# A change to a kernel

A Trainium2 kernel in raw Bass. Each change is traced through the code before it is run; then its result is given, and at the end why.

## The inputs

The reference program's inputs, by name, type and shape:

~~~text
L0_attn_x: float32 [16, 512, 128]
L0_attn_Wq: float32 [128, 128]
L0_attn_bq: float32 [128]
L0_attn_Wkd: float32 [128, 64]
L0_attn_bkd: float32 [64]
L0_attn_Wku: float32 [32, 256]
L0_attn_bku: float32 [256]
L0_attn_Wo: float32 [128, 128]
L0_attn_bo: float32 [128]
L0_ffn_w_gate: int32 [384, 128]
L0_ffn_w_up: int32 [384, 128]
L0_ffn_w_down: int32 [128, 384]
L1_attn_w_qkv: float32 [128, 384]
L1_attn_w_out: float32 [128, 128]
L1_attn_b_out: float32 [128]
L1_ffn_W_up: float32 [64, 1024]
L1_ffn_A_up: float32 [64, 64, 32]
L1_ffn_B_up: float32 [64, 64, 32]
L1_ffn_scale_up: float32 [1]
L1_ffn_bias_up: float32 [4096]
L1_ffn_W_down: float32 [64, 4096]
L1_ffn_A_down: float32 [64, 32, 64]
L1_ffn_B_down: float32 [64, 32, 64]
L1_ffn_scale_down: float32 [1]
L1_ffn_bias_down: float32 [1024]
~~~

## The kernel

This version passes the check below. Parts that the changes do not touch are left out, as marked.

~~~python
from contextlib import ExitStack
import numpy as np
import concourse.bass as bass
from concourse import mybir
F32 = mybir.dt.float32
BF16 = mybir.dt.bfloat16
I32 = mybir.dt.int32
U32 = mybir.dt.uint32
ALU = mybir.AluOpType
ACT = mybir.ActivationFunctionType
AX = mybir.AxisListType
P = 128
D = 128
RUN = 64
TOK = P * RUN
CH = 4
# ... lines 17 to 22 left out
class Stage:
# ... lines 24 to 31 left out
    def sb(self, name, shape, dt=F32):
        return self.stack.enter_context(self.nc.sbuf_tensor(f"{self.name}_{name}", shape, dt))
    def ps(self, name, shape, dt=F32):
        return self.stack.enter_context(self.nc.psum_tensor(f"{self.name}_{name}", shape, dt))
# ... lines 36 to 42 left out
def chained(eng, sem):
    n = [0]
    def link(ins):
        n[0] += 1
        ins.then_inc(sem, 1)
        eng.wait_ge(sem, n[0])
    return link
def pass_waits(eng, sem):
    eng.sem_inc(sem, 1)
def setup(nc, keep, a):
    with Stage(nc, "setup") as st:
# ... lines 54 to 56 left out
        loaded_x, loaded_w, zeroed, made = (st.sem(n) for n in ("loaded_x", "loaded_w", "zeroed", "made"))
# ... lines 58 to 76 left out
        def _(pool):
            nc.gpsimd.memset(keep["ident"][:, :], 0.0).then_inc(zeroed, 1)
            nc.gpsimd.memset(keep["half_neg"][:, :], -0.5).then_inc(zeroed, 1)
            pool.wait_ge(zeroed, 2)
# ... lines 81 to 100 left out
def layer_norm_stats(nc, keep, name):
    x, mean, rstd = keep["x"], keep["mean"], keep["rstd"]
    with Stage(nc, name) as st:
# ... lines 104 to 108 left out
        def _(dve):
# ... lines 110 to 124 left out
            nc.vector.tensor_tensor(var[:, :], var[:, :], diff[:, :], ALU.add).then_inc(var_ready, 1)
# ... lines 126 to 134 left out
def ffn(nc, keep, name):
    x, ident = keep["x"], keep["ident"]
    with Stage(nc, name) as st:
        xn = [st.sb(f"xn{k}", [P, CH, D]) for k in range(2)]
        xnT = [st.sb(f"xnT{k}", [P, CH * P]) for k in range(2)]
# ... lines 140 to 144 left out
        xn_ready, turned, xnT_ready, gated = (st.sem(n) for n in ("xn_ready", "turned", "xnT_ready", "gated"))
# ... lines 146 to 148 left out
        def _(dve):
            def norm(c, k, ring=True):
# ... lines 151 to 154 left out
                ins.then_inc(xn_ready, 1)
# ... lines 156 to 162 left out
            def add(c):
                dve.wait_ge(down_ready, c + 1)
                xs = x[:, bass.ds(c * CH, CH), :]
                nc.vector.scalar_tensor_tensor(out=xs, in0=down_ps[:, :, :], scalar=0.5, in1=xs,
                                               op0=ALU.mult, op1=ALU.add).then_inc(added, 1)
# ... lines 168 to 188 left out
        def _(pe):
            def turn(c, k, ring=True):
                pe.wait_ge(xn_ready, c + 1)
# ... lines 192 to 233 left out
        def _(act):
            def copy_turned(c, k, ring=True):
# ... lines 236 to 238 left out
                nc.scalar.copy(xnT[k][:, :], turn_ps[:, :, :].rearrange("p a b -> p (a b)")).then_inc(xnT_ready, 1)
# ... lines 240 to 267 left out
def mla_project(nc, keep, a, st0, name):
    x, ident = keep["x"], keep["ident"]
    xnT, q_dram, k_dram, v_dram = st0
    with Stage(nc, name + "t") as st:
        xn = [st.sb(f"xn{k}", [P, CH, D]) for k in range(2)]
        turn_ps = [st.ps(f"turn{k}", [P, CH, P]) for k in range(2)]
        xn_ready, turned, copied = (st.sem(n) for n in ("xn_ready", "turned", "copied"))
# ... lines 275 to 277 left out
        def _(dve):
            def norm(c, k, ring=True):
# ... lines 280 to 283 left out
                ins.then_inc(xn_ready, 1)
# ... lines 285 to 290 left out
        def _(pe):
            def turn(c, k, ring=True):
                pe.wait_ge(xn_ready, c + 1)
# ... lines 294 to 312 left out
    with Stage(nc, name + "p") as st:
# ... lines 314 to 331 left out
        def batches(eng, one, n=BATCH // 2):
# ... lines 333 to 338 left out
        def _(sp):
# ... lines 340 to 347 left out
            def store(b, k, first):
# ... lines 349 to 354 left out
                sp.dma_start(v_dram[:, bass.ds(b * NKB, NKB), :], v_sb[k][:, :, :]).then_inc(v_stored[k], 16)
# ... lines 356 to 427 left out
        def _(pe):
            pe.wait_ge(wloaded, 96)
            pe.wait_ge(cleared, 3)
            def product(b, k, first):
# ... lines 432 to 441 left out
                nc.tensor.matmul(k_ps[:, :], wku[:, 0:D], lat[k][:, :], start=True, stop=True).then_inc(k_mm, 1)
# ... lines 443 to 457 left out
def mla_attend(nc, keep, a, st0, name):
    ident, identb = keep["ident"], keep["identb"]
    xnT, q_dram, k_dram, v_dram = st0
    with Stage(nc, name) as st:
# ... lines 462 to 485 left out
        keys_ready, v_ready, x_biased = st.sem("keys_ready"), st.sem("v_ready"), st.sem("x_biased")
        score_mm, exp_done, max_mm, max_done = (st.sem(n) for n in ("score_mm", "exp_done", "max_mm", "max_done"))
        values_mm, raw_ready, raw_turned, tok_ready = (st.sem(n) for n in ("values_mm", "raw_ready", "raw_turned", "tok_ready"))
        link_sem, mstack_ready, m_turned, m_ready = (st.sem(n) for n in ("link", "mstack_ready", "m_turned", "m_ready"))
# ... lines 490 to 494 left out
        def steps(eng, one):
# ... lines 496 to 505 left out
        def _(sp):
            sp.wait_ge(cleared, 4)
            def load(i, k):
# ... lines 509 to 520 left out
                if g == 2:
                    if there(i, k - 8):
                        sp.wait_ge(v_ready, 2 * i + par - 1)
                        pass_waits(sp, sp_passed)
# ... lines 525 to 528 left out
        def _(act):
# ... lines 530 to 540 left out
            def copy_batch(i, k):
                if k % 4 == 1 and there(i, k - 2):
                    b = 2 * i + (k - 2) // 4
                    act.wait_ge(all_turned, b + 1)
                    nc.scalar.copy(xnT[:, bass.ds(b * SEQ, SEQ)], misc_ps[:, :]).then_inc(batch_done, 1)
# ... lines 546 to 571 left out
        def _(dve):
# ... lines 573 to 589 left out
            def split_max(i, k):
# ... lines 591 to 593 left out
                top, rest, parts = mx[k % 2], mrest[k % 2], mstack[k % 2]
# ... lines 595 to 600 left out
                linked(1, nc.vector.tensor_scalar(parts[:, :, :, 0], top[:, :, :], -1.0, None, ALU.mult))
                linked(2, nc.vector.scalar_tensor_tensor(out=rest[:, :, :], in0=top[:, :, :], scalar=-1.0,
                                                         in1=parts[:, :, :, 0], op0=ALU.mult, op1=ALU.subtract))
                linked(3, nc.vector.tensor_copy(parts[:, :, :, 1], rest[:, :, :]))
                linked(4, nc.vector.tensor_tensor(rest[:, :, :], rest[:, :, :], parts[:, :, :, 1], ALU.subtract))
                nc.vector.tensor_copy(parts[:, :, :, 2], rest[:, :, :]).then_inc(mstack_ready, 1)
# ... lines 607 to 624 left out
            steps(dve, step)
        @block.gpsimd
        def _(pool):
# ... lines 628 to 645 left out
            def keys(i, k):
# ... lines 647 to 650 left out
                if there(i, k - 8):
                    pool.wait_ge(score_mm, (s - 7) * NEX)
                    pass_waits(pool, pool_passed)
# ... lines 654 to 658 left out
                if g == 2:
                    pool.wait_ge(v_loaded[par], 16 * (i + 1))
                    if there(i, k - 8):
                        pool.wait_ge(values_mm, 8 * i + 4 * par - 4)
                        pass_waits(pool, pool_passed)
# ... lines 664 to 667 left out
            steps(pool, keys)
            pool.wait_ge(bo_loaded, 16)
            nc.gpsimd.tensor_tensor(keep["x"][:, :, :], keep["x"][:, :, :],
                                    bo[:, :].unsqueeze(1).broadcast_to([P, RUN, D]), ALU.add).then_inc(x_biased, 1)
            pool.wait_ge(x_biased, 1)
        @block.tensor
        def _(pe):
# ... lines 675 to 744 left out
            def turn_raw(i, k):
                if there(i, k - 1):
# ... lines 747 to 750 left out
                    elif k % 4 == 1 and there(i, k - 2):
                        pe.wait_ge(batch_done, 2 * i + (k - 2) // 4 + 1)
                    elif there(i, k - 2):
# ... lines 754 to 783 left out
            steps(pe, step)
def mla_output(nc, keep, a, st0, name):
    x, outT = keep["x"], st0[0]
    with Stage(nc, name) as st:
        wo = st.sb("wo", [P, D])
        out_ps = [st.ps(f"out{k}", [P, CH, D]) for k in range(4)]
# ... lines 790 to 805 left out
        def _(dve):
            for c in range(NCH):
                dve.wait_ge(projected, c + 1)
                xs = x[:, c * CH:(c + 1) * CH, :]
                nc.vector.tensor_tensor(xs, xs, out_ps[c % 4][:, :, :], ALU.add).then_inc(added, 1)
            dve.wait_ge(added, NCH)
def mla(nc, keep, a, name):
    with ExitStack() as ctx:
        xnT = ctx.enter_context(nc.sbuf_tensor(f"{name}_xnT", [P, TOK], F32))
        q_dram = nc.dram_tensor(f"{name}_q", [NPAIR, ROWS, TOK], BF16, kind="Internal").ap()
        k_dram = nc.dram_tensor(f"{name}_k", [NPAIR, ROWS, TOK], BF16, kind="Internal").ap()
        v_dram = nc.dram_tensor(f"{name}_v", [P, BATCH * NKB, D], F32, kind="Internal").ap()
        st0 = (xnT, q_dram, k_dram, v_dram)
# ... lines 819 to 822 left out
TOKS = 8
NS = RUN // TOKS
UI, UO = 32, 64
TAB = UI * UO
HALF = P // 2
MOE_TABLES = ("A_up", "B_up", "A_down", "B_down")
def moe_tables(nc, keep, a, tab, name):
    ident = keep["ident"]
    with Stage(nc, name) as st:
# ... lines 832 to 834 left out
        router_up, router_down = st.sb("router_up", [E, TOKS, P]), st.sb("router_down", [E, UI, 2, UO])
        bias_rows = st.sb("bias_rows", [UO, 2, UO])
        turn_ps = [st.ps(f"turn{k}", [P, TOKS, E]) for k in range(2)]
        loaded, loaded_r = [st.sem(f"loaded{k}") for k in range(2)], st.sem("loaded_r")
        link_sem, split_done, turned, copied = st.sem("link"), st.sem("split_done"), st.sem("turned"), st.sem("copied")
        zeroed, scaled, consts = st.sem("zeroed"), st.sem("scaled"), st.sem("consts")
        block = st.block()
        @block.sync
        def _(sp):
            sp.dma_start(router_up[:, :, :], a["L1_ffn_W_up"].rearrange("e (t d) -> e t d", t=TOKS)).then_inc(loaded_r, 16)
# ... lines 845 to 848 left out
            sp.dma_start(tab["bias_down"][:, :], a["L1_ffn_bias_down"].partition_broadcast(P)).then_inc(loaded_r, 16)
            sp.dma_start(tab["scale_up"][:, :], a["L1_ffn_scale_up"].partition_broadcast(P)).then_inc(loaded_r, 16)
            sp.dma_start(tab["scale_down"][:, :], a["L1_ffn_scale_down"].partition_broadcast(P)).then_inc(loaded_r, 16)
        @block.scalar
        def _(act):
# ... lines 854 to 859 left out
            for n in range(6):
                act.wait_ge(turned, n + 1)
                if n == 0:
                    out, src = tab["router_upT"][:, :, :], turn_ps[0][:, :, :]
                elif n == 1:
                    out, src = tab["bias_upT"][:, :], turn_ps[1][:, 0, :]
                else:
                    out, src = tab["router_downT"][:, (n - 2) * TOKS:(n - 1) * TOKS, :], turn_ps[n % 2][:, :, :]
# ... lines 868 to 870 left out
        def _(pe):
            pe.wait_ge(loaded_r, 8 * 16)
            for t in range(TOKS):
# ... lines 874 to 877 left out
            for n in range(4):
                pe.wait_ge(copied, n + 1)
                for t in range(TOKS):
                    mm = nc.tensor.transpose(turn_ps[n % 2][:, t, :], router_down[:, n * TOKS + t, :, :].rearrange("e h p -> e (h p)"),
# ... lines 882 to 884 left out
        def _(pool):
            nc.gpsimd.iota(tab["expert_no"][:, :, :], pattern=[[0, 2], [1, E]], base=0, channel_multiplier=0,
                           allow_small_or_imprecise_dtypes=True).then_inc(consts, 1)
            for n in ("spread", "pick_half", "pick0", "pick1"):
                nc.gpsimd.memset(tab[n][:, :], 0.0).then_inc(zeroed, 1)
            nc.gpsimd.memset(tab["euler"][:, :], float(np.e)).then_inc(zeroed, 1)
            pool.wait_ge(zeroed, 5)
            for b in range(2):
                nc.gpsimd.affine_select(out=tab["spread"][:, :], in_=tab["spread"][:, :], compare_op=ALU.not_equal,
# ... lines 894 to 897 left out
        def _(dve):
            link = chained(dve, link_sem)
            dve.wait_ge(zeroed, 5)
            for h in range(2):
                rows = slice(h * HALF, (h + 1) * HALF)
                link(nc.vector.memset(tab["pick_half"][rows, rows], 1.0))
                link(nc.vector.memset(tab["pick0"][rows, h * HALF:h * HALF + 32], 1.0))
                link(nc.vector.memset(tab["pick1"][rows, h * HALF + 32:(h + 1) * HALF], 1.0))
            dve.wait_ge(loaded_r, 8 * 16)
            link(nc.vector.tensor_scalar(tab["bias_down"][:, :], tab["bias_down"][:, :], 0.5, None, ALU.mult))
            link(nc.vector.tensor_scalar(tab["scale_down"][:, :], tab["scale_down"][:, :], 0.5, None, ALU.mult))
            for n, w in enumerate(MOE_TABLES):
                dve.wait_ge(loaded[n % 2], 32 * (n // 2 + 1))
                r, left, mid = raw[n % 2], rest[n % 2], second[n % 2]
                two, third = tab[w], tab[w + "3"]
# ... lines 913 to 915 left out
                link(nc.vector.tensor_copy(two[HALF:P, :], mid[HALF:P, :]))
                link(nc.vector.tensor_tensor(left[0:HALF, :], left[0:HALF, :], mid[0:HALF, :], ALU.subtract))
                link(nc.vector.memset(third[HALF:P, :], 0.0))
                link(nc.vector.tensor_copy(third[0:HALF, :], left[0:HALF, :]))
                dve.sem_inc(split_done, 1)
def moe(nc, keep, tab, name):
    x, ident, identb = keep["x"], keep["ident"], keep["identb"]
# ... lines 923 to 936 stand in the diff
        prob = st.sb("prob", [P, 2])
        onehot = [st.sb(f"onehot{k}", [P, 2 * E], BF16) for k in range(2)]
        spreadp = st.sb("spreadp", [P, 2, HALF])
        ohTu = st.sb("ohTu", [P, 2, 2, 2, 32], BF16)
        ohTd = st.sb("ohTd", [P, 2, P], BF16)
        probu, probd = st.sb("probu", [P, HALF]), st.sb("probd", [P, 2, HALF])
        gat_ps = [st.ps(f"gat{k}", [P, 512]) for k in range(2)]
        z_ps = [st.ps(f"z{k}", [P, 8, UO]) for k in range(2)]
        y_ps = st.ps("y", [P, 32, 32])
        misc = [st.ps(f"misc{k}", [P, 512]) for k in range(2)]
# ... lines 947 to 953 stand in the diff
        h_ps = [y_flat[:, b * 512:(b + 1) * 512].rearrange("p (n o) -> p n o", n=8) for b in range(2)]
# ... lines 955 to 963 stand in the diff
            return not isinstance(s, int) or 0 <= s + d < NS
        def before(s, j, up):
            if not isinstance(s, int) or 0 < s < NS:
                return 2 * up * s - up + j
            return j if s == 0 else 2 * up * NS - 2 * up + j
        def uses(s, j):
            if isinstance(s, int) and s == -1:
                return j - 2
            return 5 * s + 1 + j - (3 if isinstance(s, int) and s == NS else 0)
        def routing(s, down):
            if isinstance(s, int) and s == -1:
                return 0
            if isinstance(s, int) and s == NS:
                return 2 * NS - 1
            return 2 * s + (0 if down else 1)
        @block.tensor
        def _(pe):
            def gather(s, j):
                if j < 16:
                    m, w, q = j // 8, "BA"[j // 4 % 2], j % 4
                    if j % 4 == 0 and m == 0:
                        pe.wait_ge(S["free0"], uses(s - 1, 4) + 1)
                else:
                    w, m, q = "BA"[(j - 16) // 8], (j - 16) // 4 % 2, j % 4
                    if j == 16:
                        pe.wait_ge(S["free0"], uses(s, 1) + 1)
                n = before(s, j, 16)
                if j >= 2 or not isinstance(s, int) or s > 0:
                    pe.wait_ge(S["gat_read"], n - 1)
                out = gat_ps[j % 2]
                if j < 16:
                    lhs = ohTu[:, m, :, :, :].rearrange("e h k n -> e (h k n)")
                    for c, t in enumerate((w + "_up", w + "_up3")):
                        mm = nc.tensor.matmul(out[:, :], lhs, tab[t][:, q * 512:(q + 1) * 512], start=(c == 0), stop=(c == 1))
                else:
                    k, half = q // 2, q % 2
                    for c, t in enumerate((w + "_down", w + "_down3")):
                        cols = tab[t][:, :].rearrange("e (p b j) -> e p b j", b=2, j=32)
                        for h in range(2):
                            for b in range(2):
                                n0 = 64 * h + 32 * m
                                mm = nc.tensor.matmul(out[64 * h + 32 * b:64 * h + 32 * b + 32, :],
                                                      ohTd[:, k, n0:n0 + 32], cols[:, half * 16:half * 16 + 16, b, :],
                                                      start=(c == 0), stop=(c == 1))
                mm.then_inc(S["gat_mm"], 1)
            def z_free(s, j):
                if j % 8 >= 2 or not isinstance(s, int) or s > 0:
                    pe.wait_ge(S["z_read"], before(s, j, 8) - 1)
# ... lines 1012 to 1026 stand in the diff
                    pe.wait_ge(S["gat_read"], before(s, 8 * m + 8, 16))
                    pe.wait_ge(S["z_read"], before(s, 4 * m + 4, 8))
                if m == 0 and u < 2:
                    if not isinstance(s, int) or s > 1:
                        pe.wait_ge(S["y_read"], s - 1)
                if 4 * m + u >= 2 or not isinstance(s, int) or s > 0:
                    pe.wait_ge(S["h_raw"], 8 * s + 4 * m + u - 1)
                pass_waits(pe, S["pe_passed"])
                for n in range(8 * u, 8 * u + 8):
                    for h in range(2):
                        rows = slice(64 * h, 64 * h + 64)
                        mm = nc.tensor.matmul(h_ps[u % 2][rows, n % 8, :], Zu[rows, n, :], Au[rows, n, :],
                                              start=True, stop=True)
                mm.then_inc(S["h_mm"], 1)
            def down_right(s, m, u, k):
                if u == 0:
                    pe.wait_ge(S["gat_read"], before(s, 20 + 4 * m, 16))
                    pe.wait_ge(S["h_ready"], 8 * s)
                z_free(s, 8 + 4 * m + u)
                pass_waits(pe, S["pe_passed"])
                for n in range(8 * u, 8 * u + 8):
                    for h in range(2):
                        rows = slice(64 * h, 64 * h + 64)
# ... lines 1050 to 1085 stand in the diff
                pe.wait_ge(S["free1"], n)
                nc.tensor.matmul(misc[1][:, 0:E], lgT[:, :], tab["spread"][:, :], start=True, stop=True).then_inc(S["logits"], 1)
            def choices(s, down):
                pe.wait_ge(S["one_ready"], routing(s, down) + 1)
                pe.wait_ge(S["free0"], uses(s, 1 if down else 4))
                for k in range(2):
                    mm = nc.tensor.transpose(misc[0][:, :].bitcast(BF16)[:, k * P:(k + 1) * P], onehot[k][:, :], identb[:, :])
                mm.then_inc(S["oh_turned"], 1)
                pe.wait_ge(S["probs_ready"], routing(s, down) + 1)
                pe.wait_ge(S["free1"], uses(s, 1 if down else 4))
                if down:
                    mm = nc.tensor.matmul(misc[1][:, 0:P], tab["pick_half"][:, :], spreadp[:, :, :].rearrange("p k c -> p (k c)"),
                                          start=True, stop=True)
                else:
                    for k in range(2):
                        mm = nc.tensor.matmul(misc[1][:, 0:HALF], tab[f"pick{k}"][:, :], spreadp[:, k, :],
                                              start=(k == 0), stop=(k == 1))
                mm.then_inc(S["spread_mm"], 1)
            def turn_x(s):
                pe.wait_ge(S["xn_ready"], s + 2)
                for b in range(2):
                    if not (isinstance(s, int) and s == -1):
                        pe.wait_ge(S[f"free{b}"], uses(s, 2))
                    for t in range(4):
                        mm = nc.tensor.transpose(misc[b][:, t * P:(t + 1) * P], xn[:, 4 * b + t, :], ident[:, :])
# ... lines 1111 to 1127 stand in the diff
                    for u in range(4):
                        up_left(s, 0, u)
                        gather(s, 8 + u)
                    for u in range(4):
                        up_right(s, 1, u)
                        gather(s, 12 + u)
                if nxt:
                    turn_x(s)
                for u in range(4):
                    if up:
                        up_left(s, 1, u)
                    if down:
                        gather(s, 16 + u)
                if nxt:
                    router(s, False)
                if down:
                    for u in range(4):
                        down_right(s, 0, u, 1 - k)
                        gather(s, 20 + u)
                if nxt:
                    logits(s, False)
                if down:
                    for u in range(4):
                        down_right(s, 1, u, 1 - k)
                        gather(s, 24 + u)
                if nxt:
                    choices(s, False)
# ... lines 1155 to 1161 stand in the diff
            def norm(s):
                if not (isinstance(s, int) and s == -1):
                    dve.wait_ge(S["turned_x"], 2 * s + 2)
                for t in range(TOKS):
                    ins = normalize(nc, keep, xn[:, t, :], s * TOKS + TOKS + t)
                ins.then_inc(S["xn_ready"], 1)
# ... lines 1168 to 1176 stand in the diff
                dve.wait_ge(S["gat_mm"], before(s, j, 16) + 1)
                src = gat_ps[j % 2][:, :].rearrange("n (c j) -> n c j", j=32)
                if j < 16:
                    q, dst = j % 4, (Bu, Au)[j // 4 % 2]
                    out = dst[:, :, q * 16:q * 16 + 16].rearrange("j n c -> j c n")
                else:
                    t, m, q = (j - 16) // 8, (j - 16) // 4 % 2, j % 4
                    if j % 8 == 0 and not (isinstance(s, int) and s == 1):
                        dve.wait_ge(S["y_mm"], s - 1)
                    dst = (Bd, Ad)[t]
                    out = dst[:, m, :, q // 2, q % 2 * 16:q % 2 * 16 + 16].rearrange("j n c -> j c n")
                nc.vector.transpose(out, src).then_inc(S["gat_read"], 1)
            def weigh_up(s, m, u):
                dve.wait_ge(S["z_mm"], before(s, 4 * m + u, 8) + 1)
                if u == 0 and m == 0:
                    dve.wait_ge(S["free1"], uses(s - 1, 4) + 1)
                c = 32 * m + 8 * u
                nc.vector.tensor_tensor(Zu[:, 8 * u:8 * u + 8, :], z_ps[u % 2][:, :, :],
                                        probu[:, c:c + 8].unsqueeze(2).broadcast_to([P, 8, UO]), ALU.mult)\
                  .then_inc(S["z_read"], 1)
            def bias_up(s, m, u, k):
                dve.wait_ge(S["h_mm"], 8 * s + 4 * m + u + 1)
                if m == 0 and u == 0 and (not isinstance(s, int) or s > 1):
                    dve.wait_ge(S["hR_ready"], s - 1)
                nc.vector.scalar_tensor_tensor(out=hT[k][:, m, 8 * u:8 * u + 8, :], in0=h_ps[u % 2], scalar=tab["scale_up"][:, 0:1],
                                               in1=tab["bias_upT"][:, :].unsqueeze(1).broadcast_to([P, 8, UO]),
                                               op0=ALU.mult, op1=ALU.add).then_inc(S["h_raw"], 1)
            def weigh_down(s, m, u):
                dve.wait_ge(S["z_mm"], before(s, 8 + 4 * m + u, 8) + 1)
                if m == 0 and u == 0:
                    dve.wait_ge(S["free1"], uses(s, 1) + 1)
                c = 32 * m + 8 * u
                nc.vector.tensor_tensor(Bd[:, m, 8 * u:8 * u + 8, :, :],
                                        z_ps[u % 2][:, :, :].rearrange("p n (k c) -> p n k c", k=2),
                                        probd[:, :, c:c + 8].rearrange("p k n -> p n k").unsqueeze(3)
                                        .broadcast_to([P, 8, 2, 32]), ALU.mult).then_inc(S["z_read"], 1)
            def route(s, down):
# ... lines 1214 to 1218 left out
                dve.wait_ge(S["logits"], r + 1)
                nc.vector.tensor_copy(lg[:, :], misc[1][:, 0:E]).then_inc(S["free1"], 1)
                dve.wait_ge(S["free1"], uses(s, 0 if down else 3) + 1)
                pass_waits(dve, S["dve_passed"])
# ... lines 1223 to 1229 left out
                for k in range(2):
                    ins = nc.vector.tensor_scalar(onehot[k][:, :], tab["expert_no"][:, :, :].rearrange("p a e -> p (a e)"),
                                                  chosen[:, k:k + 1], None, ALU.is_equal)
                ins.then_inc(S["one_ready"], 1)
                dve.wait_ge(S["pow_done"], r + 1)
                link(4, nc.vector.tensor_scalar(den[:, :], ratio[:, :], 1.0, None, ALU.add))
                link(5, nc.vector.reciprocal(prob[:, 0:1], den[:, :]))
                link(6, nc.vector.tensor_tensor(prob[:, 1:2], ratio[:, :], prob[:, 0:1], ALU.mult))
# ... lines 1238 to 1267 stand in the diff
                    for u in range(4):
                        weigh_up(s, 1, u)
                        placed(s, 12 + u)
                for u in range(4):
                    if up:
                        bias_up(s, 1, u, k)
                    if down:
                        placed(s, 16 + u)
                for u in range(4):
                    if down:
# ... lines 1278 to 1301 stand in the diff
                        pool.wait_ge(S["pow_in"], r + 1)
                        nc.gpsimd.tensor_tensor(ratio[:, :], tab["euler"][:, :], gap[:, :], ALU.pow).then_inc(S["pow_done"], 1)
            turns(pool, turn)
        @block.scalar
        def _(act):
            def copy_logits(s, down):
                act.wait_ge(S["log_mm"], routing(s, down) + 1)
                if not (isinstance(s, int) and s == -1):
                    act.wait_ge(S["logits"], routing(s, down))
                nc.scalar.copy(lgT[:, :], misc[0][:, 0:P]).then_inc(S["free0"], 1)
            def copy_choices(s, down):
# ... lines 1313 to 1315 left out
                if down:
                    nc.scalar.copy(ohTd[:, :, :], turned.rearrange("e (k n) -> e k n", k=2)).then_inc(S["free0"], 1)
                else:
                    if has(s, 0):
                        act.wait_ge(S["gat_mm"], before(s, 16, 16))
# ... lines 1321 to 1323 left out
                    ins.then_inc(S["free0"], 1)
                act.wait_ge(S["spread_mm"], r + 1)
                if down:
                    nc.scalar.copy(probd[:, :, :], misc[1][:, 0:P].rearrange("p (k c) -> p k c", k=2)).then_inc(S["free1"], 1)
                else:
                    if has(s, 0):
                        act.wait_ge(S["z_read"], before(s, 8, 8))
                    nc.scalar.copy(probu[:, :], misc[1][:, 0:HALF]).then_inc(S["free1"], 1)
            def gelu(s, m, u, k):
                act.wait_ge(S["h_raw"], 8 * s + 4 * m + u + 1)
# ... lines 1334 to 1339 stand in the diff
                      .then_inc(S[f"free{b}"], 1)
            def for_router(s, k):
                act.wait_ge(S["h_ready"], 8 * s + 8)
                if has(s, -1):
                    act.wait_ge(S["log_mm"], routing(s, True) + 1)
                for h in range(2):
                    for o in range(2):
# ... lines 1347 to 1349 left out
                ins.then_inc(S["hR_ready"], 1)
            def turn(s, k):
                up, down, nxt = has(s, 0), has(s, -1), has(s, 1)
# ... lines 1353 to 1355 left out
                if up:
                    for u in range(4):
                        gelu(s, 0, u, k)
                if nxt:
                    copy_turned(s)
                if up:
                    for u in range(4):
                        gelu(s, 1, u, k)
                if nxt:
                    copy_logits(s, False)
                if up:
                    for_router(s, k)
                if nxt:
                    copy_choices(s, False)
            turns(act, turn)
WR = 8
WCH = RUN // WR
WKEYS = 6
WSCALE = D ** -0.5
def window(nc, keep, a, name):
    x, ident = keep["x"], keep["ident"]
    with Stage(nc, name) as st:
        wqkv, wo = st.sb("wqkv", [P, 3, D]), st.sb("wo", [P, D])
        bias = st.sb("bias", [P, D])
        inner = [st.sb(n, [P, 1]) for n in ("has_before", "has_after")]
        count = [st.sb(n, [P, 1]) for n in ("count_first", "count_last")]
        xn = st.sb("xn", [P, WR, D])
        xnT = st.sb("xnT", [P, WR, P])
        haloT = st.sb("haloT", [P, 4, P + 2])
        q = [st.sb(f"q{k}", [P, WR + 2, D]) for k in range(2)]
        kk = [st.sb(f"k{k}", [P, WR + 4, D]) for k in range(2)]
        vv = [st.sb(f"v{k}", [P, WR + 4, D]) for k in range(2)]
        k_end, v_end = st.sb("k_end", [P, 2, D]), st.sb("v_end", [P, 2, D])
        prod = [st.sb(f"prod{o}", [P, WR, D]) for o in range(WKEYS)]
# ... lines 1390 to 1394 left out
        weighed = [st.sb(f"weighed{j}", [P, WR, D]) for j in range(3)]
        oT = st.sb("oT", [P, WR, P])
        bank = [st.ps(f"bank{j}", [P, 4, D]) for j in range(4)]
        oT_ps = [st.ps(f"oT{b}", [P, 4, P]) for b in range(2)]
        out_ps = st.ps("out", [P, WR, D])
        names = ("loaded", "zeroed", "masks", "xn_ready", "filled", "moved", "carried", "prod_ready", "reduced", "link",
                 "dif_ready", "exp_done", "masked", "weighed", "accumulated", "oT_moved", "projected", "biased",
                 "added")
        S = {n: st.sem(n) for n in names}
        block = st.block()
        def turns(eng, one):
            one(-1, 1)
            one(0, 0)
            one(1, 1)
            with eng.Fori(0, WCH // 2 - 2) as i:
                one(i * 2 + 2, 0)
                one(i * 2 + 3, 1)
            one(WCH - 2, 0)
            one(WCH - 1, 1)
            one(WCH, 0)
# ... lines 1415 to 1418 left out
        def rows(c):
# ... lines 1420 to 1430 left out
        def _(pe):
# ... lines 1432 to 1436 left out
            def halo():
                pe.wait_ge(S["xn_ready"], 1)
# ... lines 1439 to 1442 left out
                pe.wait_ge(S["zeroed"], 2)
# ... lines 1444 to 1449 left out
            def turn_chunk(c):
                pe.wait_ge(S["xn_ready"], c + 2)
# ... lines 1452 to 1456 left out
            def project(c):
                pe.wait_ge(S["moved"], fill(c, 1) + 1)
                for w in range(3):
                    for b in range(2):
                        into = take(c, 2 + 2 * w + b)
                        for t in range(4):
                            mm = nc.tensor.matmul(into[:, t, :], xnT[:, 4 * b + t, :], wqkv[:, w, :], start=True, stop=True)
                        mm.then_inc(S["filled"], 1)
            def accumulate(c):
                t0, t1 = rows(c)
# ... lines 1467 to 1475 left out
            def output(c):
                t0, t1 = rows(c)
# ... lines 1478 to 1494 left out
        def _(act):
# ... lines 1496 to 1499 left out
            def halo():
                act.wait_ge(S["zeroed"], 1)
# ... lines 1502 to 1515 left out
            def move_chunk(c, k):
                for b in range(2):
                    move(c, b, xnT[:, 4 * b:4 * b + 4, :])
                for w, (dst, at) in enumerate(((q, 2), (kk, 4), (vv, 4))):
                    for b in range(2):
                        move(c, 2 + 2 * w + b, dst[k][:, at + 4 * b:at + 4 * b + 4, :])
            def attend(c):
                t0, t1 = rows(c)
                lanes = slice(t0 * HEADS, t1 * HEADS)
# ... lines 1525 to 1536 left out
            def turn(c, k):
# ... lines 1538 to 1543 left out
                elif c + 1 == WCH:
# ... lines 1545 to 1550 left out
        def _(pool):
            nc.gpsimd.memset(haloT[:, :, 0:1], 0.0).then_inc(S["zeroed"], 1)
            nc.gpsimd.memset(haloT[:, :, P + 1:P + 2], 0.0).then_inc(S["zeroed"], 1)
            def turn(c, k):
                if isinstance(c, int) and c == -1:
                    return
                t0, t1 = rows(c)
# ... lines 1558 to 1564 left out
                for o in range(WKEYS):
                    if not first(c):
                        pool.wait_ge(S["reduced"], WKEYS * c - WKEYS + o + 1)
                    keys = kk[k][:, t0 + o:t0 + o + 2 * pairs - 1:2, :].unsqueeze(2).broadcast_to([P, pairs, 2, D])
# ... lines 1569 to 1573 left out
        def _(dve):
            def edges():
                for n, at in enumerate((0, 7)):
                    nc.vector.tensor_reduce(inner[n][:, :], ident[:, at:P:8], AX.X, ALU.add).then_inc(S["masks"], 1)
                    dve.wait_ge(S["masks"], 3 * n + 1)
                    nc.vector.tensor_scalar(count[n][:, :], inner[n][:, :], -1.0, 2.0, ALU.mult, ALU.add).then_inc(S["masks"], 1)
                    nc.vector.tensor_scalar(inner[n][:, :], inner[n][:, :], -1.0, 1.0, ALU.mult, ALU.add).then_inc(S["masks"], 1)
                    dve.wait_ge(S["masks"], 3 * n + 3)
            def norm(c):
# ... lines 1583 to 1588 left out
                ins.then_inc(S["xn_ready"], 1)
            def scores(c):
                t0, t1 = rows(c)
                for o in range(WKEYS):
                    dve.wait_ge(S["prod_ready"], WKEYS * c + o + 1)
                    nc.vector.tensor_reduce(sc[:, o, t0 * HEADS:t1 * HEADS],
                                            prod[o][:, t0:t1, :].rearrange("p t (h e) -> p (t h) e", e=HD), AX.X, ALU.add)\
                      .then_inc(S["reduced"], 1)
            def probabilities(c, between):
                t0, t1 = rows(c)
                at, n = slice(t0 * HEADS, t1 * HEADS), (t1 - t0) * HEADS
# ... lines 1600 to 1611 left out
                link(3, nc.vector.tensor_tensor(half_sum[:, :, :, at], pr[:, :, 0:2, at], pr[:, :, 2:4, at], ALU.add))
                link(4, nc.vector.tensor_tensor(den[:, :, at], half_sum[:, :, 0, at], half_sum[:, :, 1, at], ALU.add))
                link(5, nc.vector.reciprocal(den[:, :, at], den[:, :, at]))
                if first(c) or last(c):
                    w, edge = (0, slice(2 * HEADS, 4 * HEADS)) if first(c) else (1, slice(0, 2 * HEADS))
# ... lines 1617 to 1622 left out
                link(8, nc.vector.tensor_tensor(pr[:, 0, 2:4, at], pr[:, 0, 2:4, at], pr[:, 1, 0:2, at], ALU.add))
            def weigh(c, k):
                t0, t1 = rows(c)
# ... lines 1626 to 1639 left out
            def add_bias(c):
                t0, t1 = rows(c)
                parts = [(t0, t1, 2.0)]
                if first(c):
                    parts = [(2, 4, count[0][:, 0:1]), (4, WR, 2.0)]
                if last(c):
                    parts = [(0, 2, count[1][:, 0:1])]
                for s0, s1, times in parts:
                    xs = x[:, bass.ds(c * WR - 2 + s0, s1 - s0), :]
                    ins = nc.vector.scalar_tensor_tensor(out=xs, in0=bias[:, :].unsqueeze(1).broadcast_to([P, s1 - s0, D]),
                                                         scalar=times, in1=xs, op0=ALU.mult, op1=ALU.add)
                ins.then_inc(S["biased"], 1)
            def add(c):
                t0, t1 = rows(c)
                dve.wait_ge(S["biased"], c + 1)
                dve.wait_ge(S["projected"], c + 1)
                xs = x[:, bass.ds(c * WR - 2 + t0, t1 - t0), :]
                nc.vector.tensor_tensor(xs, xs, out_ps[:, t0:t1, :], ALU.add).then_inc(S["added"], 1)
# ... lines 1658 to 1660 left out
            ins.then_inc(S["xn_ready"], 1)
            dve.wait_ge(S["loaded"], 48)
            def turn(c, k):
                if not isinstance(c, int) or c + 1 < WCH:
                    norm(c + 1)
                if not isinstance(c, int) or c >= 0:
                    scores(c)
                    def between():
                        add_bias(c)
                        if not first(c):
                            add(c - 1)
# ... lines 1672 to 1684 left out
def macaron(nc, a, out, stages=range(6)):
    def allocate(ctx, shapes):
        return {n: ctx.enter_context(nc.sbuf_tensor(n, shape, dt)) for n, (shape, dt) in shapes.items()}
    Stage.used = []
    with ExitStack() as ctx:
# ... lines 1690 to 1705 left out
        tab = allocate(ctx, {
# ... lines 1707 to 1741 left out
~~~

## The check

Each version is built for the chip and then run in the instruction-level simulator with its race detector on. The run must end, and the outputs must be finite and agree with the reference within bounds. A version can fail by a data race, a semaphore race, a deadlock, NaN or inf, wrong values, a read of memory that it has not written, or a refusal by the build. The simulator fills memory that was never written with NaN and refuses most reads of bytes that still belong to an earlier tile.

## Change 1, to the kernel above

~~~diff
--- before.py
+++ after.py
@@ -923,14 +923,14 @@
     with Stage(nc, name) as st:
         xn = st.sb("xn", [P, TOKS, D])
         xnT = st.sb("xnT", [P, TOKS, P])
-        xsT = st.sb("xsT", [P, 2, 32, UI])
+        xsT = st.sb("xsT", [P, 32, 2, UI])
         Bu, Au = st.sb("Bu", [P, 32, UO]), st.sb("Au", [P, 32, UO])
         Zu = st.sb("Zu", [P, 32, UO])
         hT = [st.sb(f"hT{k}", [P, 2, 32, UO]) for k in range(2)]
         hR = st.sb("hR", [P, UI, P])
         Bd = st.sb("Bd", [P, 2, 32, 2, 32])
         Ad = st.sb("Ad", [P, 2, 32, 2, 32])
-        ytok = Zu[:, :, :].rearrange("p n o -> p (n o)")[:, 0:TOKS * D]
+        ytok = xnT[:, :, :].rearrange("p t n -> p (t n)")
         lgT = st.sb("lgT", [P, P])
         lg, top, topi = st.sb("lg", [P, E]), st.sb("top", [P, 8]), st.sb("topi", [P, 8], U32)
         chosen, gap, ratio, den = st.sb("chosen", [P, 2]), st.sb("gap", [P, 1]), st.sb("ratio", [P, 1]), st.sb("den", [P, 1])
@@ -947,7 +947,7 @@
         names = ("xn_ready", "turned_x", "log_mm", "logits", "one_ready", "pow_in", "pow_done",
                  "probs_ready", "oh_turned", "spread_mm", "free0", "free1", "gat_mm",
                  "gat_read", "z_mm", "z_read", "h_mm", "h_raw", "h_ready", "hR_ready", "pe_passed", "dve_passed",
-                 "xsT_ready", "y_mm", "y_read", "x_done", "link")
+                 "xsT_ready", "y_mm", "y_read", "x_done", "link", "zeroed", "x_biased")
         S = {n: st.sem(n) for n in names}
         block = st.block()
         y_flat = y_ps[:, :, :].rearrange("p a b -> p (a b)")
@@ -955,9 +955,11 @@
         def turns(eng, one):
             one(-1, 1)
             one(0, 0)
-            with eng.Fori(0, NS // 2 - 1) as i:
-                one(i * 2 + 1, 1)
+            one(1, 1)
+            with eng.Fori(0, NS // 2 - 2) as i:
                 one(i * 2 + 2, 0)
+                one(i * 2 + 3, 1)
+            one(NS - 2, 0)
             one(NS - 1, 1)
             one(NS, 0)
         def has(s, d):
@@ -1012,15 +1014,14 @@
             def up_right(s, m, u):
                 if u == 0:
                     pe.wait_ge(S["gat_read"], before(s, 8 * m + 4, 16))
-                    if m == 0:
-                        pe.wait_ge(S["xsT_ready"], (s + 1) * 8)
+                    pe.wait_ge(S["xsT_ready"], 8 * s + 4 * m + 4)
                 z_free(s, 4 * m + u)
                 pass_waits(pe, S["pe_passed"])
                 for n in range(8 * u, 8 * u + 8):
-                    for q in range(4):
-                        rows = slice(32 * q, 32 * q + 32)
-                        mm = nc.tensor.matmul(z_ps[u % 2][rows, n % 8, :], xsT[rows, m, n, :], Bu[rows, n, :],
-                                              start=True, stop=True)
+                    for h in range(2):
+                        rows = slice(64 * h, 64 * h + 64)
+                        mm = nc.tensor.matmul(z_ps[u % 2][rows, n % 8, :], xsT[rows, n, :, :].rearrange("p k i -> p (k i)"),
+                                              Bu[rows, n, :], start=True, stop=True)
                 mm.then_inc(S["z_mm"], 1)
             def up_left(s, m, u):
                 if u == 0:
@@ -1050,36 +1051,40 @@
                         mm = nc.tensor.matmul(z_ps[u % 2][rows, n % 8, :], hT[k][rows, m, n, :],
                                               Bd[rows, m, n, :, :].rearrange("p k c -> p (k c)"), start=True, stop=True)
                 mm.then_inc(S["z_mm"], 1)
-            def down_left(s):
-                pe.wait_ge(S["gat_read"], before(s, 32, 16))
-                pe.wait_ge(S["z_read"], before(s, 16, 8))
-                if has(s, 0):
-                    pe.wait_ge(S["h_raw"], 8 * s + 8)
-                pass_waits(pe, S["pe_passed"])
-                for n in range(32):
+            def down_left(s, u):
+                if u == 0:
+                    pe.wait_ge(S["gat_read"], before(s, 32, 16))
+                    pe.wait_ge(S["z_read"], before(s, 16, 8))
+                    if has(s, 0):
+                        pe.wait_ge(S["h_raw"], 8 * s + 8)
+                    pass_waits(pe, S["pe_passed"])
+                for n in range(8 * u, 8 * u + 8):
                     for h in range(2):
                         for m in range(2):
                             rows, g = slice(64 * h, 64 * h + 64), 2 * h + m
                             for k in range(2):
                                 mm = nc.tensor.matmul(y_ps[32 * g:32 * g + 32, n, :], Ad[rows, m, n, k, :],
                                                       Bd[rows, m, n, k, :], start=(k == 0), stop=(k == 1))
-                mm.then_inc(S["y_mm"], 1)
-            def router(s, down):
-                use = 0 if down else 3
-                if down:
-                    pe.wait_ge(S["hR_ready"], s)
-                else:
-                    for b in range(2):
-                        pe.wait_ge(S[f"free{b}"], uses(s, 2) + 1)
-                pe.wait_ge(S["free0"], uses(s, use))
-                for t in range(UI if down else TOKS):
+                if u == 3:
+                    mm.then_inc(S["y_mm"], 1)
+            def router(s, down, u=0, parts=1):
+                use, steps = (0, UI) if down else (3, TOKS)
+                if u == 0:
+                    if down:
+                        pe.wait_ge(S["hR_ready"], s)
+                    else:
+                        for b in range(2):
+                            pe.wait_ge(S[f"free{b}"], uses(s, 2) + 1)
+                    pe.wait_ge(S["free0"], uses(s, use))
+                for t in range(u * steps // parts, (u + 1) * steps // parts):
                     half = slice(64 * (t % 2), 64 * (t % 2) + 64)
                     if down:
                         lhs, rhs = tab["router_downT"][:, t, :], hR[:, t, :]
                     else:
                         lhs, rhs = tab["router_upT"][:, t, :], xnT[:, t, :]
                     mm = nc.tensor.matmul(misc[0][half, 0:P], lhs, rhs, start=(t < 2), stop=(t >= (UI if down else TOKS) - 2))
-                mm.then_inc(S["log_mm"], 1)
+                if u == parts - 1:
+                    mm.then_inc(S["log_mm"], 1)
             def logits(s, down):
                 n = uses(s, 0 if down else 3)
                 pe.wait_ge(S["free0"], n + 1)
@@ -1111,17 +1116,14 @@
                     mm.then_inc(S["turned_x"], 1)
             def turn(s, k):
                 up, down, nxt = has(s, 0), has(s, -1), has(s, 1)
-                if down:
-                    router(s, True)
-                if up:
-                    for u in range(4):
-                        gather(s, u)
-                if down:
-                    logits(s, True)
                 if up:
                     for u in range(4):
                         up_right(s, 0, u)
                         gather(s, 4 + u)
+                        if down and u == 1:
+                            logits(s, True)
+                elif down:
+                    logits(s, True)
                 if down:
                     choices(s, True)
                 if up:
@@ -1155,7 +1157,13 @@
                 if down:
                     for u in range(4):
                         gather(s, 28 + u)
-                    down_left(s)
+                for u in range(4):
+                    if down:
+                        down_left(s, u)
+                    if up:
+                        router(s + 1, True, u, 4)
+                    if nxt:
+                        gather(s + 1, u)
             turns(pe, turn)
         @block.vector
         def _(dve):
@@ -1168,9 +1176,9 @@
             def square(s, u):
                 m, h, k = u // 4, u // 2 % 2, u % 2
                 if u == 0:
-                    dve.wait_ge(S["xn_ready"], s + 2)
+                    dve.wait_ge(S["xn_ready"], s + 1)
                 src, dst = 64 * h + 32 * m, 64 * h + 32 * k
-                nc.vector.transpose(xsT[dst:dst + 32, m, :, :].rearrange("j n i -> j i n"),
+                nc.vector.transpose(xsT[dst:dst + 32, :, k, :].rearrange("j n i -> j i n"),
                                     xn[src:src + 32, :, :].rearrange("n t (c j) -> n (t c) j", j=32))\
                   .then_inc(S["xsT_ready"], 1)
             def placed(s, j):
@@ -1238,30 +1246,37 @@
                 link(7, nc.vector.tensor_scalar(spreadp[:, 0, :], tab["spread"][:, :], prob[:, 0:1], None, ALU.mult))
                 nc.vector.tensor_scalar(spreadp[:, 1, :], tab["spread"][:, :], prob[:, 1:2], None, ALU.mult)\
                   .then_inc(S["probs_ready"], 1)
-            def add(s):
+            def turn_back(s):
                 dve.wait_ge(S["y_mm"], s)
                 nc.vector.transpose(ytok.rearrange("n (o p) -> n p o", p=32),
                                     y_ps[:, :, :].rearrange("o n p -> o p n")).then_inc(S["y_read"], 1)
+            def add(s):
                 dve.wait_ge(S["y_read"], s)
+                dve.wait_ge(S["x_biased"], s)
                 xs = x[:, bass.ds(s * TOKS - TOKS, TOKS), :].rearrange("p t d -> p (t d)")
                 nc.vector.scalar_tensor_tensor(out=xs, in0=ytok, scalar=tab["scale_down"][:, 0:1], in1=xs,
                                                op0=ALU.mult, op1=ALU.add).then_inc(S["x_done"], 1)
-                dve.wait_ge(S["x_done"], 2 * s - 1)
-                nc.vector.tensor_tensor(xs, xs, tab["bias_down"][:, :], ALU.add).then_inc(S["x_done"], 1)
             def turn(s, k):
-                up, down, nxt = has(s, 0), has(s, -1), has(s, 1)
+                up, down, nxt, ended = has(s, 0), has(s, -1), has(s, 1), has(s, -2)
                 if up:
                     for u in range(4):
-                        placed(s, u)
+                        weigh_up(s, 0, u)
+                        placed(s, 4 + u)
+                        if ended and u == 1:
+                            turn_back(s - 1)
+                elif ended:
+                    turn_back(s - 1)
                 if down:
                     route(s, True)
                 if up:
                     for u in range(4):
-                        weigh_up(s, 0, u)
-                        placed(s, 4 + u)
-                    for u in range(4):
                         bias_up(s, 0, u, k)
                         placed(s, 8 + u)
+                        square(s, 4 + u)
+                        if ended and u == 1:
+                            add(s - 1)
+                elif ended:
+                    add(s - 1)
                 if nxt:
                     norm(s)
                 if up:
@@ -1278,24 +1293,31 @@
                         weigh_down(s, 0, u)
                         placed(s, 20 + u)
                     if nxt:
-                        square(s, u)
+                        square(s + 1, u)
                 if nxt:
                     route(s, False)
-                for u in range(4):
-                    if down:
+                if down:
+                    for u in range(4):
                         weigh_down(s, 1, u)
                         placed(s, 24 + u)
-                    if nxt:
-                        square(s, 4 + u)
-                if down:
                     for u in range(4):
                         placed(s, 28 + u)
-                    add(s)
+                if nxt:
+                    for u in range(4):
+                        placed(s + 1, u)
+            nc.vector.memset(xsT[:, :, :, :], 0.0).then_inc(S["zeroed"], 1)
+            dve.wait_ge(S["zeroed"], 1)
             turns(dve, turn)
-            dve.wait_ge(S["x_done"], 2 * NS)
+            turn_back(NS)
+            add(NS)
+            dve.wait_ge(S["x_done"], NS)
         @block.gpsimd
         def _(pool):
             def turn(s, k):
+                if has(s, 0):
+                    pool.wait_ge(S["xn_ready"], s + 1)
+                    xs = x[:, bass.ds(s * TOKS, TOKS), :].rearrange("p t d -> p (t d)")
+                    nc.gpsimd.tensor_tensor(xs, xs, tab["bias_down"][:, :], ALU.add).then_inc(S["x_biased"], 1)
                 for down in (True, False):
                     if has(s, -1 if down else 1):
                         r = routing(s, down)
@@ -1334,6 +1356,8 @@
                 hs = hT[k][:, m, 8 * u:8 * u + 8, :]
                 nc.scalar.activation(hs, hs, ACT.Gelu).then_inc(S["h_ready"], 1)
             def copy_turned(s):
+                if has(s, -2):
+                    act.wait_ge(S["x_done"], s - 1)
                 for b in range(2):
                     act.wait_ge(S["turned_x"], 2 * s + 3 + b)
                     nc.scalar.copy(xnT[:, 4 * b:4 * b + 4, :].rearrange("p t n -> p (t n)"), misc[b][:, :])\
~~~

### Trace

1. Hunks in diff order.
 - `xsT` becomes `[P, 32, 2, UI]`, same bytes. `ytok` moves from `Zu` to `xnT`.
 - Semaphores `zeroed` and `x_biased` are added.
 - `turns` peels turn 1 and pairs the loop as (even, odd).
 - `up_right` waits `8*s + 4*m + 4` and multiplies 64-row blocks.
 - `down_left` (y_ps) and `router` (misc[0]) are cut into four parts.
 - PE `turn` moves gathers 0..3 and the down router into the previous turn.
 - `square` changes its wait and destination.
 - `add` splits into `turn_back` and `add`. DVE `turn` is reordered, and a memset is added before `turns(dve, turn)`.
 - Pool adds the bias to `x`. ACT `copy_turned` gains a wait on `x_done`.

2. Trip count. NS = 64/8 = 8. The turns are -1, 0, 1, then i = 0, 1 giving 2, 3, 4, 5, then 6, 7, 8. Parities are 1, 0, 1, 0, 1, 0, 1, 0, 1, 0, as before. `has(s, -2)` is true for every symbolic s (2..5), and by arithmetic for 6, 7, 8; it is false for 1. That agrees with the peel.

3. Block product. `square` writes `xsT[dst:dst + 32, :, k, :]` with dst = 64h+32k. Within a 64-row group, rows of half k fill only columns k. The other blocks hold the memset zero. The product `lhsT.T @ rhs` with K = 64 and M = 64 gives row 32k+i from only the 32 rows of k, as the old 32-row product did. Row starts 0 and 64 are legal and the operand is contiguous over (k i). The memset is followed by `dve.wait_ge(S["zeroed"], 1)` before the first transpose, and PE reads after `xsT_ready`. The zeros are never overwritten, because dst and k are tied.

4. `xsT_ready` counts. Turn -1 runs `square(0, 0..3)`: 4. Turn 0 runs `square(0, 4..7)`: 8, then `square(1, 0..3)`: 12. Entering turn s the count is 8s+4, which m = 0 wants; m = 1 wants 8s+8. In turn 7, m = 1 gets 64. The counts agree.

5. Is the single xsT overwritten while PE still reads it? `square(s, 4)` follows `weigh_up(s, 0, 3)`, which waited `z_mm` for the last m = 0 product. `square(s + 1, 0)` follows `weigh_up(s, 1, 3)`. Both are closed by `dve.wait_ge(S["z_mm"], before(s, 4 * m + u, 8) + 1)`.

6. xn. `square(s + 1, 0)` waits xn_ready s+2, and `norm(s)` is increment s+2. `square(s, 7)` reads xn before `norm(s)` rewrites it on the same queue. Is that a hazard? It is a write after read on VectorE, where the Trainium skill states a strict FIFO and that the next op does not start until the pipe empties; its stale-data warning concerns read after write. PE's transposes of old xn are covered by `turned_x` 2s+2.

7. Gather numbering. Turn s formerly ran 0..31. Now 0..3 of turn s+1 follow 28..31 of turn s, so the sequence is unchanged. Turn -1 makes 0..3, and turn 0 starts at 4. At s = 1, `before(1, 0, 16)` = 16 equals the count after turn 0's first sixteen. At s = 8, j = 16 gives 240, equal to 32*7-16+32. DVE appends `placed(s + 1, u)` after `placed(s, 28 + u)`, the same sequence.

8. Do early gathers read an old ohTu? `gather(s + 1, 0)` waits free0 `uses(s, 4) + 1`: 3 for s = -1, 6 for s = 0. `choices(s, False)` is already issued on PE and the ACT copy needs only that and earlier gathers. Bu written by `placed(s + 1, 0)` was last read by `up_right(s, 1, 3)`, whose z_mm DVE waited for.

9. Early router. `router(s + 1, True, 0, 4)` waits `hR_ready` s+1, incremented by `for_router(s)`, and free0 5(s+1)+1. For s = 0 that is 6: three from turn -1 and three from turn 0. For s = 7, uses(8, 0) = 38: 3+3+6*5 = 36 plus two in turn 7. `log_mm` becomes 3 after turn 0, which is routing(1, True)+1. Parts cover t 0..7, 8..15, 16..23 and 24..31; starts fall at t 0, 1 and stops at 30, 31. Between parts PE writes y_ps and gat_ps, other banks, so no `start` clears misc[0]'s bits. `for_router(s+1)` waits log_mm before rewriting hR.

10. Does the new place of `logits(s, True)` deadlock? PE issues up_right(s, 0, 0..1) first. DVE serves weigh_up 0..3 and placed 4..7 before `route(s, True)`, so it does not need logits earlier. PE's free0 wait is met by the ACT copy, which depends on log_mm already raised. For s = 8 the `elif down` branch issues it. No cycle.

11. y_ps, which aliases h_ps. `down_left` raises y_mm once, at u = 3. `turn_back(s-1)` runs in turn s after `placed(s, 5)`, waiting y_mm s-1. `up_left(s, 0, 0..1)` waits y_read s-1 for s > 1: value 1 at s = 2. In turn 8 no up_left exists. Does down_left(8) overwrite y of turn 7? It waits gat_read `before(8, 32, 16)`, and those DVE transposes stand after `turn_back(7)` in a strict FIFO. Closed. In other turns `h_raw` 8s+8 orders it after the DVE reads of h_ps.

12. ytok over xnT. Both have 1024 fp32 columns. Can `turn_back(s-1)` in turn s overwrite xnT while `router(s-1, False)` reads it? DVE passed `route(s-1, False)` in turn s-1, whose `logits` wait follows free0 from `copy_logits`, which waited log_mm. Closed. `add(s-1)` reads ytok after y_read. `copy_turned(s)` waits x_done s-1, and `add` now increments once, so add(1) gives 1 at s = 2. In turn 8 and after, nothing copies to xnT. DVE's own `turn_back(8)` follows `add(7)` on the queue. PE's next router read waits free0/free1 from the copies.

13. Could ACT's x_done wait form a cycle? `add(s-1)` sits after bias_up(s, 0, 1) and square 5. Its needs are y_read and x_biased s-1, both earlier. gelu(s, 0, 2..3) precede copy_turned and need only later bias_up, which does not wait for copy_turned. The next `norm(s)` and `turn_x(s)` follow. No cycle.

14. Bias on Pool. Turn s waits xn_ready s+1, the completion of norm(s-1), the last reader of tokens 8s..8s+7. Pool increments x_biased to s+1; `add(s + 1)` on the same tokens waits s+1. add(1) waits 1, from turn 0; add(8) waits 8, from turn 7. Both operands are SBUF, so GpSimd may access them. The sum only changes rounding order. Pool's later `pow_in` waits depend on DVE, which needs x_biased only from turn s-2.

15. Tail. `turn_back(NS)` waits y_mm 8, `add(NS)` waits y_read 8 and x_biased 8, and x_done reaches 8. Turn 1 runs neither turn_back nor add, so the calls are 1..8, each once.

16. The wait and inner lines of `copy_choices` and the first ACT lines of `turn` are left out; they are unchanged and nothing printed contradicts the order assumed.

17. Weighing. Every moved read found an ordering line. The riskiest access is the `turn_back` write into xnT, closed by the route/log_mm chain before it and `act.wait_ge(S["x_done"], s - 1)` after it. The single xsT buffer comes next, closed by z_mm. The remaining risk lies in unseen lines. The forecast is a pass.

Verdict before the run: it passes the check (chance of passing: 85 in 100).

### Result

The version failed with a data race.

~~~text
RaceCondition: Single-core race (core 0)
WRITE(moe0_xn) without proper synchronization with prior op READ(moe0_xn) which is DVE instruction #1991, but this WRITE is only synchronized with DVE instructions through #1990.
Prior Instruction I-14466 : DVE StreamTranspose out=[dt.float32@moe0_xsT_set+65568:[[2048, 32], [1, 32], [64, 32]]] in=[dt.float32@moe0_xn_set+32768:[[1024, 32], [1, 1024]]]  update:S[moe0_xsT_ready]++1
Current Instruction I-14478 : DVE TensorScalarPtr wait:S[moe0_turned_x]>=2 out=[dt.float32@moe0_xn_set:[[1024, 128], [1, 128]]] in=[dt.float32@x_set+1024:[[8192, 128], [1, 128]], dt.float32@mean_set+8:[[64, 128], [1, 1]], dt.float32@rstd_set+8:[[64, 128], [1, 1]]] op0=AluOpType.subtract reverse0=False op1=AluOpType.mult reverse1=False apply_transpose=False is_tensor_scalar_addr=False is_scalar_tensor_tensor=False is_tensor_tensor_scan=False negate_second_output=False 
~~~

## Trying a fix

The current instruction is the first write of `norm(0)`: it waits `turned_x` at 2 and reads `x_set+1024`, token 8. The prior one, DVE #1991, reads `xn` from partition 64 into `xsT` at partition 96: `square(0, 7)`. The write is synchronized with DVE only through #1990. The change moved squares 4 to 7 behind `placed(s, 8 + u)`, so `square(s, 4 + u)` at u = 3 directly precedes `norm(s)`. `turned_x` covers only PE's reads, and step 6 took queue order as enough. A repair has to make `norm(s)` wait for the transposes' completions: four counted before turn s = 0, eight per turn, hence 8s + 8 after square 7. Placing that wait in `norm` keeps the new order. No other printed DVE pair made adjacent by the change shares bytes unguarded.

~~~diff
--- before.py
+++ after.py
@@ -1171,4 +1171,5 @@
                 if not (isinstance(s, int) and s == -1):
                     dve.wait_ge(S["turned_x"], 2 * s + 2)
+                    dve.wait_ge(S["xsT_ready"], 8 * s + 8)
                 for t in range(TOKS):
                     ins = normalize(nc, keep, xn[:, t, :], s * TOKS + TOKS + t)
~~~

At `norm(s)` exactly 8s + 8 increments of `xsT_ready` have been issued: 8 at s = 0 and 56 at s = 6. All come from earlier DVE instructions, so the wait covers `square(s, 7)` and cannot deadlock. Turn -1 stays exempt, since no transpose precedes it. The remaining risk is a second fault hidden behind this one, in `ytok` over `xnT` or in the left-out lines; the printed waits there close when recounted, so a pass is likelier. Chance of passing: 86 in 100.

The patched version passed the check.

The pass confirms that waiting for the eight transposes closes the race; the patched version was not run on a chip. The patch cures the fault for the check, giving up queueing `norm(s)` before they finish; a wait before the call in `turn` would serve too. "from partition 64 into `xsT` at partition 96: `square(0, 7)`" is false: 32768 / 1024 and 65568 / 2048 give partition 32 on both sides, `square(0, 5)`.

## Why change 1 failed

The rule comes from the message: for this checker, issue order on VectorE is no synchronization, and being next to the write in the queue is not what counts. A read of `xn` is covered only when a wait or an explicit drain proves it complete.

The latest such proof before `norm(0)` is the wait of `placed(0, 11)` for gather 11, which itself waited `gat_read` 10, so `placed(0, 9)` is done. The next VectorE instruction, `square(0, 5)`, is the first one uncovered, and `square(0, 6)` and `square(0, 7)` are uncovered too.

Before the change, `up_right` at m = 0 waited for all eight squares and `weigh_up` waited for its product.

A chip probably suffers nothing. By the Trainium skill's VectorE page (a model), an instruction whose input starts in another quadrant than the last read is held until all earlier ones finish. `square(0, 7)` reads from partition 96, `norm` from partition 0. Not run.

On a chip. Only the checker objects to this; by the code and the pages no harm to the result on a chip follows (not run).

The trace in hindsight. Step 6 is false as the check counts. It raised the right pair, `square(s, 7)` against `norm(s)`, and closed it on "strict FIFO" and the emptying pipe. The same VectorE page adds that a next op that is not held starts earlier, and between two VectorE instructions the checker counts only completions proved by a wait or an explicit drain.

The printed diff shows what was lost. The old wait `(s + 1) * 8` at m = 0 became 8s+4, and VectorE's first wait for a product of m = 1, which is the one gated on 8s+8, stands behind `norm(s)`. Step 4 recounted these values correctly but never asked what the old wait had protected. The patched version restores that proof in `norm`.

Step 12 leans on the queue as well for `turn_back(8)` after `add(7)`. A better reason exists: `down_left(8)` waits for `gat_read` increments of transposes issued after `add(7)`, so `y_mm` carries the proof.

Step 17 repeats the error of step 6: "Every moved read found an ordering line" is false, since the last squares had only queue order before `norm(s)`, and the fault lay in printed lines, not in unseen ones.

To carry over. When a reader moves nearer to a later overwrite on the same VectorE queue, or a wait count is split, find the semaphore wait that proves the last read complete before the write; for this checker queue order does not.
